# A change to a kernel

A Trainium2 kernel in raw Bass. Each change is traced through the code before it is run; then its result is given, and at the end why.

## The inputs

From the reference program:

~~~python
kernel_name = 'mk_conv_seq_d2_conv_nchw256_r4_748b8f'
~~~

The reference program's inputs, by name, type and shape:

~~~text
x: float32 [4, 64, 32, 32]
L0_conv_W_value: float32 [64, 64]
L0_conv_b_value: float32 [64]
L0_conv_W_off: float32 [64, 64]
L0_conv_b_off: float32 [64]
L0_conv_W_attn: float32 [64, 32]
L0_conv_b_attn: float32 [32]
L0_conv_W_out: float32 [64, 64]
L0_conv_b_out: float32 [64]
L1_conv_move0_bias: float32 [1, 64, 1, 1]
L1_conv_conv_w: float32 [64, 64, 3, 3]
L1_conv_bn_gamma: float32 [64]
L1_conv_bn_beta: float32 [64]
L1_conv_move1_bias: float32 [1, 64, 1, 1]
L1_conv_prelu_a: float32 [64]
L1_conv_move2_bias: float32 [1, 64, 1, 1]
~~~

## The kernel

This version passes the check below.

~~~python
from contextlib import ExitStack
import numpy as np
import concourse.bass as bass
from concourse import mybir
F32 = mybir.dt.float32
BF16 = mybir.dt.bfloat16
I32 = mybir.dt.int32
ALU = mybir.AluOpType
ACT = mybir.ActivationFunctionType
AX = mybir.AxisListType
B, C, H, W = 4, 64, 32, 32
HEADS, POINTS = 8, 4
HD = C // HEADS
HP = HEADS * POINTS
NQ = H * W
PAIR = 2
G = B // PAIR
P = PAIR * C
YH = 2
RH = H // YH
HALF = RH * W
NCH = HALF // P
TAPS = 4
NT = TAPS * TAPS
TAP0 = -2
VECTOR_LINES = (2, 3)
GPSIMD_ROWS = (0, 1, 2)
GPSIMD_PAIRS = (0, 1)
VP = H + TAPS
HW = W // 2
SEG = HW + TAPS - 1
CP = W + 2
K = 3
BN_EPS = 1e-5
p_bv, p_bo, p_move0, p_gamma, p_beta, p_move1, p_prelu, p_move2 = range(8)
p_off = 8
p_att = p_off + 2
NPRM = p_att + HP
def constants():
    j = np.arange(W)
    second = (j >= W // 2).astype(np.float64)
    pos = np.linspace(0.0, 1.0, W) * W - 0.5 - j - second
    sel = np.zeros((P, G, P), np.float32)
    for g in range(G):
        for i in range(PAIR):
            for h in range(HEADS):
                row = g * C + i * HP + h * POINTS
                sel[row:row + POINTS, g, i * C + h * HD:i * C + (h + 1) * HD] = 1.0
    eye = np.eye(C)
    avg = np.block([[eye, eye], [eye, eye]]) * 0.5
    diff = np.block([[eye, -eye], [-eye, eye]]) * 0.5
    rows = [pos, j + second, -j, [-(TAP0 + k) for k in range(TAPS)], [0.5, -1.5]]
    rows = np.tile(np.concatenate(rows)[None], (P, 1))
    return np.concatenate([rows, sel.reshape(P, G * P), np.eye(P), avg, diff], 1).astype(np.float32)
c_pos, c_abs, c_neg = 0, W, 2 * W
c_tap = 3 * W
c_mid = c_tap + TAPS
c_sel = c_mid + 2
c_eye = c_sel + G * P
c_avg = c_eye + P
c_dif = c_avg + P
NCONST = c_dif + P
def deformable_attention_then_binary_conv(nc, x, const, w_in, w_out, params, w_conv, w_abs, out):
    ctx = ExitStack()
    with ctx:
        def sb(name, shape, dt=F32):
            return ctx.enter_context(nc.sbuf_tensor(name, shape, dt))
        def sem(name):
            return ctx.enter_context(nc.semaphore(name))
        xs = sb("xs", [P, G, NQ])
        cst = sb("cst", [P, NCONST])
        win = sb("win", [P, 3 * PAIR * HP + P])
        wp = win[:, 0:3 * PAIR * HP].rearrange("p (k n) -> p k n", k=3)
        wv = win[:, 3 * PAIR * HP:]
        wo = sb("wo", [P, P])
        ones = sb("ones", [P, P])
        top_ones = sb("top_ones", [P, P])
        prm = sb("prm", [P, NPRM])
        wcf = sb("wcf", [P, K * K * C])
        wab = sb("wab", [P, K * K * C])
        wcb = sb("wcb", [P, K * K, P], BF16)
        vpad = sb("vpad", [P, G, VP, 2, SEG])
        u = sb("u", [P, 2, YH, HALF])
        tab = sb("tab", [P, 3, HALF])
        hat = sb("hat", [P, 2, 2 * TAPS, HALF])
        ay = sb("ay", [P, 2, TAPS, HALF])
        lsub = sb("lsub", [P, YH, HALF])
        ex = sb("ex", [P, YH, HALF])
        prob = sb("prob", [P, YH, HALF])
        lmax = sb("lmax", [P, YH, HALF // POINTS])
        lsum = sb("lsum", [P, YH, HALF // POINTS])
        lrec = sb("lrec", [P, YH, HALF // POINTS])
        a = sb("a", [P, TAPS, HALF])
        PR = 8
        prod = sb("prod", [P, PR, G, HALF])
        sum2 = sb("sum2", [P, 2, 2, G, HALF])
        sum4 = sb("sum4", [P, 2, G, HALF])
        sum8 = sb("sum8", [P, G, HALF])
        over = sb("over", [P, 2 * YH])
        overt = sb("overt", [P, 2, HALF])
        overs = sb("overs", [P, 2, HALF])
        flag = sb("flag", [1, 2])
        flagi = sb("flagi", [1, 1], I32)
        x1 = sb("x1", [P, G, NQ])
        sg = sb("sg", [P, G, CP, CP], BF16)
        wabs = sb("wabs", [P, K * K * C])
        bns = sb("bns", [P, G * YH, 6])
        mv = sb("mv", [P, 2])
        st = sb("st", [P, 16])
        spare = prod[:].rearrange("p r g n -> p (r g n)")
        def share(i, n, of=spare):
            return of[:, i * NQ:(i + n) * NQ]
        zz, zr, zq, res = (share(2 * i, 2).rearrange("p (g n) -> p g n", g=G) for i in range(4))
        gxy = share(0, 2).rearrange("p (d n) -> p d n", d=2)
        gt = share(2, 2).rearrange("p (d n) -> p d n", d=2)
        gatt, gay, ga = share(4, 1), share(5, 1), share(6, 1)
        gacc = share(0, 2, sum2[:].rearrange("p m j g n -> p (m j g n)")).rearrange("p (g n) -> p g n", g=G)
        banks = [ctx.enter_context(nc.psum_tensor(f"banks{i}", [P, G, HALF], F32)) for i in range(4)]
        bank = [banks[i // 2][:, i % 2, :] for i in range(8)]
        ps_out = [[bank[0], bank[1]], [bank[2], bank[3]]]
        ps_w = [banks[2], banks[3]]
        ps_y = [[bank[0], bank[1]], [bank[6], bank[7]]]
        ps_v = [[bank[0], bank[1]], [bank[7], bank[3]]]
        ps_off = [[bank[4], bank[5]], [bank[0], bank[1]]]
        ps_log = [bank[6], bank[3]]
        ps_att = [bank[2], bank[3]]
        ps_flag = bank[2]
        s_x = [sem(f"x_in{yh}") for yh in range(YH)]
        s_cst = sem("const_in")
        s_win = sem("weights_in")
        s_prm = sem("params_in")
        s_late = sem("late_weights_in")
        s_zero = sem("memsets_done")
        s_first = sem("first_row_set")
        s_off = sem("offsets_ready")
        s_log = sem("logits_ready")
        s_v = sem("values_ready")
        s_vp = sem("upper_values_stored")
        s_vlow = sem("lower_values_stored")
        s_u = sem("positions_ready")
        s_abs = sem("abs_ready")
        s_hat = sem("hats_ready")
        s_exp = sem("exp_ready")
        s_max = sem("max_ready")
        s_sub = sem("sub_ready")
        s_sum = sem("sums_ready")
        s_rec = sem("recips_ready")
        s_prob = sem("probs_ready")
        s_att = sem("probs_turned")
        s_ay = sem("ay_ready")
        s_a = sem("tap_weights_ready")
        s_ap = sem("last_tap_weights_ready")
        s_w = sem("spread_ready")
        s_p = sem("products_ready")
        s_s2 = sem("pair_sums_ready")
        s_s4 = sem("row_sums_ready")
        s_s8 = sem("two_rows_sums_ready")
        s_o = sem("projected")
        s_ov1 = sem("over_abs")
        s_ov = sem("over_ready")
        s_last = sem("last_pair_sums_ready")
        s_seven = sem("row_6_and_pair_ready")
        s_fps = sem("flag_summed")
        s_f1 = sem("flag_steps")
        s_flag = sem("flag_ready")
        s_x1 = sem("x1_ready")
        s_sg = sem("signs_ready")
        s_wc = sem("conv_weights_ready")
        s_wab = sem("abs_weights_ready")
        s_pre = sem("bn_constants")
        s_y = sem("conv_ready")
        s_bns = sem("bn_stats_done")
        s_mv = sem("bn_aggregated")
        s_pair = sem("bn_paired")
        s_st = sem("bn_steps")
        s_sd = sem("bn_root")
        s_k = sem("bn_scale_ready")
        s_z = sem("z_ready")
        s_r = sem("relu_ready")
        s_q = sem("line_ready")
        s_l = sem("vector_line_ready")
        s_res = sem("result_ready")
        s_done = sem("stored")
        s_ga = sem("g_weights_ready")
        s_gw = sem("g_spread_ready")
        s_gt = sem("g_probs_turned")
        s_gd = sem("g_steps")
        s_gc = sem("g_accumulated")
        s_go = sem("g_projected")
        s_gx = sem("g_x1_ready")
        s_gs = sem("g_signs_ready")
        def chunk(t, g, yh):
            return t[:, g, yh * HALF:(yh + 1) * HALF]
        def rows(ap):
            return ap.rearrange("p (y x) -> p y x", x=W)
        def along(ap, d):
            n = ap.shape[1]
            return ap.unsqueeze(1).to_broadcast([P, RH, n]) if d == 0 else ap.unsqueeze(2).to_broadcast([P, n, W])
        def sel_of(g):
            return cst[:, c_sel + g * P:c_sel + (g + 1) * P]
        def v_window(g, yh, ky, kx):
            y0 = yh * RH + ky + yh
            return vpad[:, g, y0:y0 + RH, :, kx:kx + HW].rearrange("p g y a x -> p g (y a) x")
        def values_of(g, yh):
            y0 = yh * RH - TAP0
            r = vpad[:, g, y0:y0 + RH, 0, -TAP0:]
            return bass.AP(r.tensor, r.offset, [r.ap[0], [2 * SEG, RH], [SEG + TAP0, 2], [1, HW + 1]])
        def both_halves(ap):
            r = rows(ap)
            return bass.AP(r.tensor, r.offset, [r.ap[0], [W, RH], [HW - 1, 2], [1, HW + 1]])
        def by_half_row(ap):
            return ap.rearrange("p g (n x) -> p g n x", x=HW)
        def is_gpsimds(t):
            return t % TAPS == TAPS - 1 and t // TAPS in GPSIMD_ROWS
        def weights_done(t):
            return sum(is_gpsimds(n) == is_gpsimds(t) for n in range(t + 1))
        def products_done(t, g):
            n = NT * YH - 2
            return t + 1 if t < n else n + 2 * (t - n) + g + 1
        block = ctx.enter_context(nc.Block())
        @block.sync
        def _(sp):
            for yh in range(YH):
                for g in range(G):
                    src = x[PAIR * g:PAIR * (g + 1)].rearrange("b c h w -> (b c) (h w)")
                    sp.dma_start(chunk(xs, g, yh), src[:, yh * HALF:(yh + 1) * HALF]).then_inc(s_x[yh], 16)
                if yh == 0:
                    sp.dma_start(cst[:], const).then_inc(s_cst, 16)
            sp.dma_start(wo[:], w_out).then_inc(s_late, 16)
            sp.dma_start(wcf[:], w_conv).then_inc(s_late, 16)
            sp.dma_start(wab[:], w_abs).then_inc(s_late, 16)
            n = 0
            for yh in range(YH):
                for g in range(G):
                    n += 1
                    sp.wait_ge(s_res, n)
                    dst = out[PAIR * g:PAIR * (g + 1)].rearrange("b c h w -> (b c) (h w)")
                    sp.dma_start(dst[:, yh * HALF:(yh + 1) * HALF], chunk(res, g, yh)).then_inc(s_done, 16)
            sp.wait_ge(s_done, 16 * G * YH)
        @block.tensor
        def _(pe):
            def offsets(yh):
                for d in range(2):
                    for g in range(G):
                        mm = pe.matmul(ps_off[yh][d][g * C:(g + 1) * C, :], wp[:, d, :], chunk(xs, g, yh), start=True, stop=True)
                    mm.then_inc(s_off, 1)
            def logits_bias(yh):
                pe.matmul(ps_log[yh][:], top_ones[:], prm[:, p_att:p_att + HP].unsqueeze(1).to_broadcast([P, HALF // HP, HP]),
                          start=True, stop=False, skip_group_check=True)
            def logits(yh):
                for n in range(NCH):
                    for g in range(G):
                        at = n * P + g * C
                        q = yh * HALF + n * P
                        mm = pe.matmul(ps_log[yh][:, at:at + C], xs[:, g, q:q + P], wp[:, 2, :], start=False,
                                       stop=(n == NCH - 1 and g == G - 1), skip_group_check=True)
                mm.then_inc(s_log, 1)
            def values(yh):
                for g in range(G):
                    pe.matmul(ps_v[yh][g][:], wv, chunk(xs, g, yh), start=True, stop=True).then_inc(s_v, 1)
            def turn(yh):
                pe.wait_ge(s_prob, yh + 1)
                for n in range(NCH):
                    mm = pe.transpose(ps_att[yh][:, n * P:(n + 1) * P], prob[:, yh, n * P:(n + 1) * P], cst[:, c_eye:c_eye + P])
                mm.then_inc(s_att, 1)
            def spread(t):
                pe.wait_ge(s_ap if is_gpsimds(t) else s_a, weights_done(t))
                if t >= 2:
                    pe.wait_ge(s_p, products_done(t - 2, G - 1))
                for g in range(G):
                    pe.matmul(ps_w[t % 2][:, g, :], sel_of(g), a[:, t % TAPS, :], start=True, stop=True).then_inc(s_w, 1)
            def project_two_rows(j):
                yh = j // 2
                pe.wait_ge(s_s8, j + 1)
                if j == 0:
                    pe.wait_ge(s_late, 48)
                    pe.wait_ge(s_u, 4)
                if j == 2:
                    pe.wait_ge(s_ay, 2 * TAPS)
                    pe.wait_ge(s_f1, 1)
                for g in range(G):
                    mm = pe.matmul(ps_out[yh][g][:], wo[:], sum8[:, g, :], start=(j != 1), stop=(j == 1))
                mm.then_inc(s_o, 1)
            def project_last(j):
                for g in range(G):
                    if j == 0:
                        pe.wait_ge(s_seven, g + 1)
                        pe.matmul(ps_out[1][g][:], wo[:], sum4[:, 1, g, :], start=False, stop=False)
                    else:
                        pe.wait_ge(s_last, G + g + 1)
                        pe.matmul(ps_out[1][g][:], wo[:], sum2[:, 1, 1, g, :], start=False, stop=True).then_inc(s_o, 1)
            def convolve_row(yh, g, ky, first_row, last_row):
                for kx in range(K):
                    y0 = yh * RH + first_row + ky
                    mm = pe.matmul(ps_y[yh][g][:, first_row * W:last_row * W], wcb[:, ky * K + kx, :],
                                   sg[:, g, y0:y0 + last_row - first_row, kx:kx + W], start=(ky == 0 and kx == 0),
                                   stop=(ky == K - 1 and kx == K - 1 and last_row == RH), skip_group_check=True)
                return mm
            def convolve_above(g, ky):
                convolve_row(0, g, ky, 0, RH if ky < K - 1 else RH - 1)
            def convolve_rest(g):
                convolve_row(0, g, 2, RH - 1, RH).then_inc(s_y, 1)
                for ky in range(K):
                    mm = convolve_row(1, g, ky, 0, RH)
                mm.then_inc(s_y, 1)
            pe.wait_ge(s_zero, 1)
            for n in range(2):
                pe.matmul(bank[5][:], ones[:], ones[:].unsqueeze(1).to_broadcast([P, HALF // P, P]), start=True, stop=True)
            pe.wait_ge(s_first, 2)
            pe.wait_ge(s_prm, 16)
            logits_bias(0)
            pe.wait_ge(s_win, 16)
            pe.wait_ge(s_x[0], 32)
            logits(0)
            offsets(0)
            pe.wait_ge(s_x[1], 32)
            values(0)
            pe.wait_ge(s_cst, 16)
            turn(0)
            values(1)
            for t in range(NT * YH):
                if t == 0:
                    pe.wait_ge(s_u, 2)
                if t == 1:
                    pe.wait_ge(s_sub, 1)
                    pe.wait_ge(s_vlow, 2)
                spread(t)
                if t == 2:
                    logits_bias(1)
                    logits(1)
                if t == 3:
                    pe.wait_ge(s_vp, 2)
                    offsets(1)
                if t == 11:
                    turn(1)
                if t == 14:
                    pe.wait_ge(s_ov, 4)
                    pe.wait_ge(s_ay, TAPS)
                    pe.matmul(ps_flag[0:1, 0:4], ones[:, 0:1], over[:], start=True, stop=True).then_inc(s_fps, 1)
                if t in (18, 25, 30):
                    project_two_rows((18, 25, 30).index(t))
                if t == 29:
                    pe.wait_ge(s_wc, 2)
                    pe.wait_ge(s_sg, 2)
                    for ky in range(K):
                        convolve_above(0, ky)
            project_last(0)
            convolve_above(1, 0)
            project_last(1)
            convolve_above(1, 1)
            convolve_above(1, 2)
            pe.wait_ge(s_flag, 1)
            beyond = pe.value_load(flagi[0:1, 0:1], min_val=0, max_val=1)
            with pe.If(beyond > 0):
                pe.wait_ge(s_x1, 4)
                for n in range(2 * NCH):
                    mm = pe.transpose(bank[n // NCH][:, (n % NCH) * P:(n % NCH + 1) * P],
                                      prob[:, n // NCH, (n % NCH) * P:(n % NCH + 1) * P], cst[:, c_eye:c_eye + P])
                mm.then_inc(s_gt, 1)
                with pe.Fori(0, NQ) as key:
                    pe.wait_ge(s_ga, key + 1)
                    for g in range(G):
                        for yh in range(YH):
                            mm = pe.matmul(bank[4 + 2 * yh + g][:], sel_of(g), ga[:, yh * HALF:(yh + 1) * HALF],
                                           start=True, stop=True)
                    mm.then_inc(s_gw, 1)
                pe.wait_ge(s_gc, 1)
                for yh in range(YH):
                    for g in range(G):
                        mm = pe.matmul(ps_out[yh][g][:], wo[:], chunk(gacc, g, yh), start=True, stop=True)
                mm.then_inc(s_go, 1)
                pe.wait_ge(s_gs, 4)
                for g in range(G):
                    for ky in range(K):
                        convolve_above(g, ky)
            pe.end_ifs()
            pe.wait_ge(s_p, products_done(NT * YH - 1, G - 1))
            for g in range(G):
                pe.wait_ge(s_sg, 3 + g)
                convolve_rest(g)
            pe.wait_ge(s_mv, 1)
            pe.matmul(bank[4][:, 0:2], cst[:, c_avg:c_avg + P], mv[:, 0:2], start=True, stop=True)
            pe.matmul(bank[4][:, 2:3], cst[:, c_dif:c_dif + P], mv[:, 0:1], start=True, stop=True,
                      skip_group_check=True).then_inc(s_pair, 1)
        @block.scalar
        def _(act):
            act.dma_start(prm[:], params).then_inc(s_prm, 16)
            act.dma_start(win[:], w_in).then_inc(s_win, 16)
            order = [(0, 0, 0), (0, 1, 0), (0, 0, 1), (0, 0, 2), (0, 0, 3), (0, 1, 1), (0, 1, 2), (0, 1, 3)]
            order += [(1, d, k) for d in range(2) for k in range(TAPS)]
            def distance(n):
                yh, d, k = order[n]
                act.wait_ge(s_u, 2 * yh + d + 1)
                if n >= 3:
                    act.wait_ge(s_hat, n - 2)
                nc.scalar.activation(tab[:, n % 3, :], u[:, d, yh, :], ACT.Abs, bias=cst[:, c_tap + k:c_tap + k + 1]).then_inc(s_abs, 1)
            def hats(first, last):
                distance(first)
                for n in range(first, last):
                    if n + 1 < last:
                        distance(n + 1)
                    yh, d, k = order[n]
                    act.wait_ge(s_abs, n + 1)
                    nc.scalar.activation(hat[:, yh, d * TAPS + k, :], tab[:, n % 3, :], ACT.Relu, bias=1.0, scale=-1.0).then_inc(s_hat, 1)
            act.wait_ge(s_sub, 1)
            nc.scalar.activation(ex[:, 0, :], lsub[:, 0, :], ACT.Exp).then_inc(s_exp, 1)
            act.wait_ge(s_cst, 16)
            hats(0, 1)
            hats(1, 2)
            act.wait_ge(s_prm, 16)
            act.wait_ge(s_zero, 2)
            for g in range(G):
                act.wait_ge(s_v, g + 1)
                nc.scalar.activation(values_of(g, 0), both_halves(ps_v[0][g][:]), ACT.Identity,
                                     bias=prm[:, p_bv:p_bv + 1]).then_inc(s_vp, 1)
            hats(2, 8)
            act.wait_ge(s_sub, 2)
            nc.scalar.activation(ex[:, 1, :], lsub[:, 1, :], ACT.Exp).then_inc(s_exp, 1)
            hats(8, 16)
            for n in range(2 * YH):
                yh, d = divmod(n, 2)
                if n >= 2:
                    act.wait_ge(s_ov, n - 1)
                nc.scalar.activation(overt[:, n % 2, :], u[:, d, yh, :], ACT.Abs, bias=cst[:, c_mid:c_mid + 1]).then_inc(s_ov1, 1)
                act.wait_ge(s_ov1, n + 1)
                nc.scalar.activation(overs[:, n % 2, :], overt[:, n % 2, :], ACT.Relu, bias=cst[:, c_mid + 1:c_mid + 2],
                                     accum_out=over[:, n:n + 1]).then_inc(s_ov, 1)
            act.wait_ge(s_late, 48)
            act.wait_ge(s_zero, 3)
            for i in range(PAIR):
                at = slice(i * C, (i + 1) * C)
                nc.scalar.activation(wcb[at, :, at], wcf[at, :].rearrange("p (k c) -> p k c", k=K * K), ACT.Sign).then_inc(s_wc, 1)
            nc.scalar.activation(wabs[:], wab[:], ACT.Abs, accum_out=st[:, 0:1]).then_inc(s_wab, 1)
            act.wait_ge(s_wab, 1)
            nc.scalar.activation(st[:, 1:2], st[:, 0:1], ACT.Identity, scale=1.0 / (K * K * C)).then_inc(s_pre, 1)
            nc.scalar.activation(st[:, 4:5], prm[:, p_beta:p_beta + 1], ACT.Identity, bias=prm[:, p_move1:p_move1 + 1]).then_inc(s_pre, 1)
            nc.scalar.activation(st[:, 5:6], prm[:, p_prelu:p_prelu + 1], ACT.Identity, scale=-1.0, bias=1.0).then_inc(s_pre, 1)
            act.wait_ge(s_pre, 1)
            nc.scalar.activation(st[:, 2:3], st[:, 1:2], ACT.Identity, scale=st[:, 1:2]).then_inc(s_pre, 1)
            nc.scalar.activation(st[:, 3:4], prm[:, p_gamma:p_gamma + 1], ACT.Identity, scale=st[:, 1:2]).then_inc(s_pre, 1)
            act.wait_ge(s_zero, 4)
            def signs(wait_on, done):
                for n in range(G * YH):
                    yh, g = divmod(n, G)
                    act.wait_ge(wait_on, n + 1)
                    nc.scalar.activation(sg[:, g, 1 + yh * RH:1 + (yh + 1) * RH, 1:1 + W], rows(chunk(x1, g, yh)), ACT.Sign,
                                         bias=prm[:, p_move0:p_move0 + 1]).then_inc(done, 1)
            signs(s_x1, s_sg)
            act.wait_ge(s_flag, 1)
            beyond = act.value_load(flagi[0:1, 0:1], min_val=0, max_val=1)
            with act.If(beyond > 0):
                signs(s_gx, s_gs)
            act.end_ifs()
            nc.scalar.activation(st[:, 14:15], ones[:, 0:1], ACT.Sqrt)
            act.wait_ge(s_st, 3)
            nc.scalar.activation(st[:, 8:9], st[:, 7:8], ACT.Sqrt).then_inc(s_sd, 1)
            act.wait_ge(s_k, 3)
            for n in range(G * YH):
                yh, g = divmod(n, G)
                act.wait_ge(s_z, n + 1)
                nc.scalar.activation(chunk(zr, g, yh), chunk(zz, g, yh), ACT.Relu, bias=st[:, 12:13]).then_inc(s_r, 1)
                if n not in VECTOR_LINES:
                    nc.scalar.activation(chunk(zq, g, yh), chunk(zz, g, yh), ACT.Identity, bias=st[:, 13:14],
                                         scale=prm[:, p_prelu:p_prelu + 1]).then_inc(s_q, 1)
        @block.gpsimd
        def _(pool):
            pool.memset(ones[:], 1.0).then_inc(s_zero, 1)
            pool.memset(vpad[:].rearrange("p g y a x -> p (g y a x)"), 0.0).then_inc(s_zero, 1)
            pool.memset(wcb[:].rearrange("p k c -> p (k c)"), 0.0).then_inc(s_zero, 1)
            pool.memset(sg[:].rearrange("p g y x -> p (g y x)"), 0.0).then_inc(s_zero, 1)
            def last_weight(m):
                if m not in GPSIMD_ROWS:
                    return
                yh, ky = divmod(m, TAPS)
                pool.wait_ge(s_ay, m + 1)
                pool.wait_ge(s_hat, 5 if yh == 0 else 12)
                if m >= 1:
                    pool.wait_ge(s_w, 2 * TAPS * m)
                pool.tensor_tensor(a[:, TAPS - 1, :], ay[:, yh, ky, :], hat[:, yh, TAPS - 1, :], ALU.mult).then_inc(s_ap, 1)
            last_weight(0)
            for m in range(TAPS * YH - 1):
                for j in range(2):
                    t = TAPS * m + 2 * j
                    pool.wait_ge(s_p, products_done(t + 1, G - 1))
                    if m >= 2:
                        pool.wait_ge(s_s4, m - 1)
                    pool.tensor_tensor(sum2[:, m % 2, j], prod[:, t % PR], prod[:, (t + 1) % PR], ALU.add).then_inc(s_s2, 1)
                last_weight(m + 1)
                pool.wait_ge(s_s2, 2 * m + 2)
                if m >= 2:
                    pool.wait_ge(s_s8, m // 2)
                pool.tensor_tensor(sum4[:, m % 2], sum2[:, m % 2, 0], sum2[:, m % 2, 1], ALU.add).then_inc(s_s4, 1)
                if m % 2 and m // 2 in GPSIMD_PAIRS:
                    if m > 1:
                        pool.wait_ge(s_o, m // 2)
                    pool.wait_ge(s_s4, m + 1)
                    pool.tensor_tensor(sum8[:], sum4[:, 0], sum4[:, 1], ALU.add).then_inc(s_s8, 1)
        @block.vector
        def _(dve):
            def positions(yh, d):
                dve.wait_ge(s_off, 2 * yh + d + 1)
                at = cst[:, c_pos:c_pos + W] if d == 0 else cst[:, c_pos + yh * RH:c_pos + (yh + 1) * RH]
                nc.vector.scalar_tensor_tensor(out=rows(u[:, d, yh, :]), in0=rows(ps_off[yh][d][:]),
                                               scalar=prm[:, p_off + d:p_off + d + 1], in1=along(at, d), op0=ALU.add,
                                               op1=ALU.add).then_inc(s_u, 1)
            def grouped(ap):
                return ap.rearrange("p (n k) -> p n k", k=POINTS)
            def spread_points(ap):
                return ap.unsqueeze(2).to_broadcast([P, HALF // POINTS, POINTS])
            def softmax_head(yh):
                dve.wait_ge(s_log, yh + 1)
                nc.vector.tensor_reduce(lmax[:, yh, :], grouped(ps_log[yh][:]), AX.X, ALU.max).then_inc(s_max, 1)
                dve.wait_ge(s_max, yh + 1)
                nc.vector.tensor_tensor(grouped(lsub[:, yh, :]), grouped(ps_log[yh][:]), spread_points(lmax[:, yh, :]),
                                        ALU.subtract).then_inc(s_sub, 1)
            def softmax_sum(yh):
                dve.wait_ge(s_exp, yh + 1)
                nc.vector.tensor_reduce(lsum[:, yh, :], grouped(ex[:, yh, :]), AX.X, ALU.add).then_inc(s_sum, 1)
            def softmax_recip(yh):
                dve.wait_ge(s_sum, yh + 1)
                nc.vector.reciprocal(lrec[:, yh, :], lsum[:, yh, :]).then_inc(s_rec, 1)
            def softmax_scale(yh):
                dve.wait_ge(s_rec, yh + 1)
                nc.vector.tensor_tensor(grouped(prob[:, yh, :]), grouped(ex[:, yh, :]), spread_points(lrec[:, yh, :]),
                                        ALU.mult).then_inc(s_prob, 1)
            def store_lower_values():
                dve.wait_ge(s_zero, 2)
                for g in range(G):
                    dve.wait_ge(s_v, G + g + 1)
                    nc.vector.tensor_scalar(values_of(g, 1), both_halves(ps_v[1][g][:]), prm[:, p_bv:p_bv + 1], None,
                                            ALU.add).then_inc(s_vlow, 1)
            def attend(yh, ky):
                dve.wait_ge(s_att, yh + 1)
                dve.wait_ge(s_hat, (2 if ky == 0 else 5 + ky) if yh == 0 else 13 + ky)
                nc.vector.tensor_tensor(ay[:, yh, ky, :], ps_att[yh][:], hat[:, yh, TAPS + ky, :], ALU.mult).then_inc(s_ay, 1)
            def weight(t):
                if is_gpsimds(t):
                    return
                yh, k = divmod(t, NT)
                ky, kx = divmod(k, TAPS)
                dve.wait_ge(s_ay, yh * TAPS + ky + 1)
                dve.wait_ge(s_hat, (1 if kx == 0 else 2 + kx) if yh == 0 else 9 + kx)
                if t >= TAPS:
                    dve.wait_ge(s_w, 2 * (t - TAPS + 1))
                nc.vector.tensor_tensor(a[:, t % TAPS, :], ay[:, yh, ky, :], hat[:, yh, kx, :], ALU.mult).then_inc(s_a, 1)
            def product(t):
                yh, k = divmod(t, NT)
                ky, kx = divmod(k, TAPS)
                if t == 0:
                    dve.wait_ge(s_vp, 2)
                    dve.wait_ge(s_vlow, 2)
                if t >= PR:
                    dve.wait_ge(s_s2, (t - PR) // 2 + 1)
                both = slice(0, G)
                for g in ([both] if t < NT * YH - 2 else [slice(g, g + 1) for g in range(G)]):
                    dve.wait_ge(s_w, 2 * t + g.stop)
                    nc.vector.tensor_tensor(by_half_row(prod[:, t % PR, g, :]), by_half_row(ps_w[t % 2][:, g, :]),
                                            v_window(g, yh, ky, kx), ALU.mult).then_inc(s_p, 1)
            def residual_of(yh, g, done):
                nc.vector.scalar_tensor_tensor(out=chunk(x1, g, yh), in0=ps_out[yh][g][:], scalar=prm[:, p_bo:p_bo + 1],
                                               in1=chunk(xs, g, yh), op0=ALU.add, op1=ALU.add).then_inc(done, 1)
            def residual(yh, done):
                for g in range(G):
                    residual_of(yh, g, done)
            def two_rows(j):
                dve.wait_ge(s_s4, 2 * j + 2)
                if j:
                    dve.wait_ge(s_o, j)
                nc.vector.tensor_tensor(sum8[:], sum4[:, 0], sum4[:, 1], ALU.add).then_inc(s_s8, 1)
            def last_pair(j):
                m = TAPS * YH - 1
                dve.wait_ge(s_s4, m - 1)
                for g in range(G):
                    t = TAPS * m + 2 * j
                    dve.wait_ge(s_p, products_done(t + 1, g))
                    nc.vector.tensor_tensor(sum2[:, 1, j, g, :], prod[:, t % PR, g, :], prod[:, (t + 1) % PR, g, :],
                                            ALU.add).then_inc(s_last, 1)
            def row_6_and_pair():
                dve.wait_ge(s_s4, TAPS * YH - 1)
                for g in range(G):
                    dve.wait_ge(s_last, g + 1)
                    nc.vector.tensor_tensor(sum4[:, 1, g, :], sum4[:, 0, g, :], sum2[:, 1, 0, g, :], ALU.add).then_inc(s_seven, 1)
            nc.vector.memset(top_ones[:], 0.0).then_inc(s_first, 1)
            dve.wait_ge(s_first, 1)
            nc.vector.memset(top_ones[0:1, :], 1.0).then_inc(s_first, 1)
            softmax_head(0)
            dve.wait_ge(s_cst, 16)
            dve.wait_ge(s_prm, 16)
            positions(0, 0)
            softmax_sum(0)
            softmax_recip(0)
            positions(0, 1)
            softmax_scale(0)
            attend(0, 0)
            weight(0)
            store_lower_values()
            weight(1)
            for t in range(NT * YH):
                if t % TAPS == 2 and t + 2 < NT * YH:
                    attend(*divmod((t + 2) // TAPS, TAPS))
                if t == 3:
                    softmax_head(1)
                if t == 4:
                    positions(1, 0)
                    positions(1, 1)
                if t == 6:
                    softmax_sum(1)
                if t == 7:
                    softmax_recip(1)
                if t == 8:
                    softmax_scale(1)
                if t == 17:
                    dve.wait_ge(s_fps, 1)
                    nc.vector.reduce_sum(flag[:, 0:1], ps_flag[0:1, 0:4], AX.X).then_inc(s_f1, 1)
                if t == 19:
                    dve.wait_ge(s_f1, 1)
                    nc.vector.tensor_scalar(flagi[:], flag[:, 0:1], 0.0, None, ALU.is_gt).then_inc(s_flag, 1)
                if t + 2 < NT * YH:
                    weight(t + 2)
                product(t)
                if t == 27:
                    dve.wait_ge(s_o, 2)
                    residual(0, s_x1)
                if t in (12, 20, 28) and (t - 12) // 8 not in GPSIMD_PAIRS:
                    two_rows((t - 12) // 8)
                if t == NT * YH - 2:
                    last_pair(0)
                    row_6_and_pair()
            last_pair(1)
            for g in range(G):
                dve.wait_ge(s_o, 4 + g)
                residual_of(1, g, s_x1)
            beyond = dve.value_load(flagi[0:1, 0:1], min_val=0, max_val=1)
            with dve.If(beyond > 0):
                dve.wait_ge(s_gt, 1)
                for yh in range(YH):
                    nc.vector.tensor_copy(gatt[:, yh * HALF:(yh + 1) * HALF], bank[yh][:]).then_inc(s_gd, 1)
                    for d in range(2):
                        at = cst[:, c_abs:c_abs + W] if d == 0 else cst[:, c_abs + yh * RH:c_abs + (yh + 1) * RH]
                        nc.vector.tensor_tensor(rows(gxy[:, d, yh * HALF:(yh + 1) * HALF]), rows(u[:, d, yh, :]), along(at, d),
                                                ALU.add).then_inc(s_gd, 1)
                nc.vector.memset(gacc[:].rearrange("p g n -> p (g n)"), 0.0).then_inc(s_gd, 1)
                def general_hat(axis, key, times, into, base, done):
                    dve.wait_ge(s_gd, base)
                    nc.vector.tensor_scalar(gt[:, 0, :], gxy[:, axis, :], cst[:, bass.ds(c_neg + key, 1)], 1.0, ALU.add,
                                            ALU.add).then_inc(s_gd, 1)
                    dve.wait_ge(s_gd, base + 1)
                    nc.vector.tensor_scalar(gt[:, 1, :], gt[:, 0, :], -1.0, 2.0, ALU.mult, ALU.add).then_inc(s_gd, 1)
                    dve.wait_ge(s_gd, base + 2)
                    nc.vector.tensor_tensor(gt[:, 0, :], gt[:, 0, :], gt[:, 1, :], ALU.min).then_inc(s_gd, 1)
                    dve.wait_ge(s_gd, base + 3)
                    nc.vector.scalar_tensor_tensor(out=into, in0=gt[:, 0, :], scalar=0.0, in1=times, op0=ALU.max,
                                                   op1=ALU.mult).then_inc(done, 1)
                SETUP, PER_Y, PER_X = 7, 4, 3 + G * YH
                with dve.Fori(0, H) as key_y:
                    at_y = SETUP + key_y * (PER_Y + PER_X * W)
                    general_hat(1, key_y, gatt, gay, at_y, s_gd)
                    for half in range(2):
                        with dve.Fori(0, HW) as key_x:
                            at_x = at_y + PER_Y + PER_X * HW * half + PER_X * key_x
                            general_hat(0, half * HW + key_x, gay, ga, at_x, s_ga)
                            dve.wait_ge(s_gw, W * key_y + half * HW + 1 + key_x)
                            for g in range(G):
                                first = (2 * -TAP0) * SEG + -TAP0 + half * (SEG - 1)
                                value = vpad[:, g].rearrange("p y a x -> p (y a x)")[
                                    :, bass.ds(key_y * (2 * SEG) + key_x + first, 1)]
                                for yh in range(YH):
                                    nc.vector.scalar_tensor_tensor(out=chunk(gacc, g, yh), in0=bank[4 + 2 * yh + g][:], scalar=value,
                                                                   in1=chunk(gacc, g, yh), op0=ALU.mult,
                                                                   op1=ALU.add).then_inc(s_gd, 1)
                dve.wait_ge(s_gd, SETUP + H * (PER_Y + PER_X * W))
                dve.sem_inc(s_gc, 1)
                dve.wait_ge(s_go, 1)
                dve.wait_ge(s_sg, 4)
                for yh in range(YH):
                    residual(yh, s_gx)
            dve.end_ifs()
            for n in range(G * YH):
                g, yh = divmod(n, YH)
                dve.wait_ge(s_y, n + 1)
                nc.vector.bn_stats(bns[:, n, :], ps_y[yh][g][:]).then_inc(s_bns, 1)
            dve.wait_ge(s_bns, G * YH)
            nc.vector.bn_aggr(mv[:], bns[:].rearrange("p n s -> p (n s)")).then_inc(s_mv, 1)
            dve.wait_ge(s_pair, 1)
            nc.vector.tensor_copy(st[:, 9:12], bank[4][:, 0:3]).then_inc(s_st, 1)
            dve.wait_ge(s_st, 1)
            dve.wait_ge(s_pre, 5)
            nc.vector.scalar_tensor_tensor(out=st[:, 6:7], in0=st[:, 11:12], scalar=st[:, 11:12], in1=st[:, 10:11], op0=ALU.mult,
                                           op1=ALU.add).then_inc(s_st, 1)
            dve.wait_ge(s_st, 2)
            nc.vector.tensor_scalar(st[:, 7:8], st[:, 6:7], st[:, 2:3], BN_EPS, ALU.mult, ALU.add).then_inc(s_st, 1)
            dve.wait_ge(s_sd, 1)
            nc.vector.reciprocal(st[:, 6:7], st[:, 8:9]).then_inc(s_st, 1)
            dve.wait_ge(s_st, 4)
            nc.vector.scalar_tensor_tensor(out=st[:, 8:9], in0=st[:, 6:7], scalar=st[:, 6:7], in1=st[:, 7:8], op0=ALU.mult,
                                           op1=ALU.mult).then_inc(s_st, 1)
            dve.wait_ge(s_st, 5)
            nc.vector.tensor_scalar(st[:, 11:12], st[:, 8:9], -0.5, 1.5, ALU.mult, ALU.add).then_inc(s_st, 1)
            dve.wait_ge(s_st, 6)
            nc.vector.scalar_tensor_tensor(out=st[:, 10:11], in0=st[:, 11:12], scalar=st[:, 6:7], in1=st[:, 3:4], op0=ALU.mult,
                                           op1=ALU.mult).then_inc(s_k, 1)
            dve.wait_ge(s_k, 1)
            nc.vector.scalar_tensor_tensor(out=st[:, 12:13], in0=st[:, 9:10], scalar=st[:, 10:11], in1=st[:, 4:5], op0=ALU.mult,
                                           op1=ALU.subtract, reverse1=True).then_inc(s_k, 1)
            dve.wait_ge(s_k, 2)
            nc.vector.tensor_scalar(st[:, 13:14], st[:, 12:13], prm[:, p_prelu:p_prelu + 1], prm[:, p_move2:p_move2 + 1], ALU.mult, ALU.add).then_inc(s_k, 1)
            def scaled(n):
                yh, g = divmod(n, G)
                nc.vector.scalar_tensor_tensor(out=chunk(zz, g, yh), in0=ps_y[yh][g][:], scalar=st[:, 10:11], in1=chunk(x1, g, yh),
                                               op0=ALU.mult, op1=ALU.add).then_inc(s_z, 1)
            def line(n):
                yh, g = divmod(n, G)
                dve.wait_ge(s_z, n + 1)
                nc.vector.tensor_scalar(chunk(zq, g, yh), chunk(zz, g, yh), prm[:, p_prelu:p_prelu + 1], st[:, 13:14], ALU.mult,
                                        ALU.add).then_inc(s_l, 1)
            def prelu(n):
                yh, g = divmod(n, G)
                dve.wait_ge(s_r, n + 1)
                if n in VECTOR_LINES:
                    dve.wait_ge(s_l, VECTOR_LINES.index(n) + 1)
                else:
                    dve.wait_ge(s_q, n + 1)
                nc.vector.scalar_tensor_tensor(out=chunk(res, g, yh), in0=chunk(zr, g, yh), scalar=st[:, 5:6], in1=chunk(zq, g, yh),
                                               op0=ALU.mult, op1=ALU.add).then_inc(s_res, 1)
            scaled(0)
            scaled(1)
            scaled(2)
            scaled(3)
            prelu(0)
            line(2)
            prelu(1)
            line(3)
            prelu(2)
            prelu(3)
def kernel(**inputs):
    import concourse.bacc as _bacc
    from concourse.bass_utils import run_bass_kernel_spmd as _run
    def get(name):
        return np.ascontiguousarray(inputs[name])
    def blocks(w):
        out = np.zeros((P, w.shape[1] * PAIR), w.dtype)
        for i in range(PAIR):
            out[i * w.shape[0]:(i + 1) * w.shape[0], i * w.shape[1]:(i + 1) * w.shape[1]] = w
        return out
    w_off = get("L0_conv_W_off").reshape(C, HP, 2)
    w_proj = np.stack([blocks(w_off[:, :, 0]), blocks(w_off[:, :, 1]), blocks(get("L0_conv_W_attn"))], 1)
    conv_w = get("L1_conv_conv_w")
    params = [get(n).reshape(C) for n in ("L0_conv_b_value", "L0_conv_b_out", "L1_conv_move0_bias", "L1_conv_bn_gamma",
                                          "L1_conv_bn_beta", "L1_conv_move1_bias", "L1_conv_prelu_a", "L1_conv_move2_bias")]
    arrays = {
        "x": get("x"),
        "const": constants(),
        "w_in": np.concatenate([w_proj.reshape(P, -1), blocks(get("L0_conv_W_value"))], 1),
        "w_out": blocks(get("L0_conv_W_out")),
        "params": np.concatenate([np.tile(np.stack(params, 1), (PAIR, 1)), np.tile(get("L0_conv_b_off").reshape(HP, 2), (B, 1)),
                                  np.tile(get("L0_conv_b_attn").reshape(1, HP), (P, 1))], 1),
        "w_conv": np.tile(conv_w.transpose(1, 2, 3, 0).reshape(C, K * K * C), (PAIR, 1)),
        "w_abs": np.tile(conv_w.reshape(C, C * K * K), (PAIR, 1)),
    }
    arrays = {n + "_dram": np.ascontiguousarray(v) for n, v in arrays.items()}
    nc = _bacc.Bacc("TRN2", target_bir_lowering=False, num_devices=1)
    args = [nc.dram_tensor(n, v.shape, F32, kind="ExternalInput").ap() for n, v in arrays.items()]
    args.append(nc.dram_tensor("out_dram", (B, C, H, W), F32, kind="ExternalOutput").ap())
    deformable_attention_then_binary_conv(nc, *args)
    r = _run(nc, [arrays], core_ids=[0])
    return r.results[0]["out_dram"]
~~~

## The check

Each version is built for the chip and then run in the instruction-level simulator with its race detector on. The run must end, and the outputs must be finite and agree with the reference within bounds. A version can fail by a data race, a semaphore race, a deadlock, NaN or inf, wrong values, a read of memory that it has not written, or a refusal by the build. The simulator fills memory that was never written with NaN and refuses most reads of bytes that still belong to an earlier tile.

## Change 1, to the kernel above

~~~diff
--- before.py
+++ after.py
@@ -90,7 +90,7 @@
         lmax = sb("lmax", [P, YH, HALF // POINTS])
         lsum = sb("lsum", [P, YH, HALF // POINTS])
         lrec = sb("lrec", [P, YH, HALF // POINTS])
-        a = sb("a", [P, TAPS, HALF])
+        a = sb("a", [P, 2, TAPS, HALF])
         PR = 8
         prod = sb("prod", [P, PR, G, HALF])
         sum2 = sb("sum2", [P, 2, 2, G, HALF])
@@ -213,7 +213,10 @@
         def is_gpsimds(t):
             return t % TAPS == TAPS - 1 and t // TAPS in GPSIMD_ROWS
         def weights_done(t):
-            return sum(is_gpsimds(n) == is_gpsimds(t) for n in range(t + 1))
+            row = t // TAPS
+            if is_gpsimds(t):
+                return sum(m in GPSIMD_ROWS for m in range(row + 1))
+            return t + 1 if row == 0 else TAPS - (0 in GPSIMD_ROWS) + row
         def products_done(t, g):
             n = NT * YH - 2
             return t + 1 if t < n else n + 2 * (t - n) + g + 1
@@ -268,7 +271,7 @@
                 if t >= 2:
                     pe.wait_ge(s_p, products_done(t - 2, G - 1))
                 for g in range(G):
-                    pe.matmul(ps_w[t % 2][:, g, :], sel_of(g), a[:, t % TAPS, :], start=True, stop=True).then_inc(s_w, 1)
+                    pe.matmul(ps_w[t % 2][:, g, :], sel_of(g), a[:, t // TAPS % 2, t % TAPS, :], start=True, stop=True).then_inc(s_w, 1)
             def project_two_rows(j):
                 yh = j // 2
                 pe.wait_ge(s_s8, j + 1)
@@ -331,7 +334,7 @@
                 if t == 3:
                     pe.wait_ge(s_vp, 2)
                     offsets(1)
-                if t == 11:
+                if t == 10:
                     turn(1)
                 if t == 14:
                     pe.wait_ge(s_ov, 4)
@@ -474,9 +477,9 @@
                 yh, ky = divmod(m, TAPS)
                 pool.wait_ge(s_ay, m + 1)
                 pool.wait_ge(s_hat, 5 if yh == 0 else 12)
-                if m >= 1:
-                    pool.wait_ge(s_w, 2 * TAPS * m)
-                pool.tensor_tensor(a[:, TAPS - 1, :], ay[:, yh, ky, :], hat[:, yh, TAPS - 1, :], ALU.mult).then_inc(s_ap, 1)
+                if m >= 2:
+                    pool.wait_ge(s_w, 2 * TAPS * (m - 1))
+                pool.tensor_tensor(a[:, m % 2, TAPS - 1, :], ay[:, yh, ky, :], hat[:, yh, TAPS - 1, :], ALU.mult).then_inc(s_ap, 1)
             last_weight(0)
             for m in range(TAPS * YH - 1):
                 for j in range(2):
@@ -534,15 +537,18 @@
                 dve.wait_ge(s_hat, (2 if ky == 0 else 5 + ky) if yh == 0 else 13 + ky)
                 nc.vector.tensor_tensor(ay[:, yh, ky, :], ps_att[yh][:], hat[:, yh, TAPS + ky, :], ALU.mult).then_inc(s_ay, 1)
             def weight(t):
-                if is_gpsimds(t):
-                    return
-                yh, k = divmod(t, NT)
-                ky, kx = divmod(k, TAPS)
-                dve.wait_ge(s_ay, yh * TAPS + ky + 1)
-                dve.wait_ge(s_hat, (1 if kx == 0 else 2 + kx) if yh == 0 else 9 + kx)
-                if t >= TAPS:
-                    dve.wait_ge(s_w, 2 * (t - TAPS + 1))
-                nc.vector.tensor_tensor(a[:, t % TAPS, :], ay[:, yh, ky, :], hat[:, yh, kx, :], ALU.mult).then_inc(s_a, 1)
+                dve.wait_ge(s_ay, 1)
+                dve.wait_ge(s_hat, 1 if t == 0 else 2 + t)
+                nc.vector.tensor_tensor(a[:, 0, t, :], ay[:, 0, 0, :], hat[:, 0, t, :], ALU.mult).then_inc(s_a, 1)
+            def weights(m):
+                yh, ky = divmod(m, TAPS)
+                n = TAPS - (m in GPSIMD_ROWS)
+                dve.wait_ge(s_ay, m + 1)
+                dve.wait_ge(s_hat, 1 + n if yh == 0 else 8 + n)
+                if m >= 2:
+                    dve.wait_ge(s_w, 2 * TAPS * (m - 1))
+                nc.vector.tensor_tensor(a[:, m % 2, 0:n, :], ay[:, yh, ky, :].unsqueeze(1).to_broadcast([P, n, HALF]),
+                                        hat[:, yh, 0:n, :], ALU.mult).then_inc(s_a, 1)
             def product(t):
                 yh, k = divmod(t, NT)
                 ky, kx = divmod(k, TAPS)
@@ -596,8 +602,9 @@
             store_lower_values()
             weight(1)
             for t in range(NT * YH):
-                if t % TAPS == 2 and t + 2 < NT * YH:
-                    attend(*divmod((t + 2) // TAPS, TAPS))
+                m = t // TAPS + 1
+                if t % TAPS == 1 and m < TAPS * YH:
+                    attend(*divmod(m, TAPS))
                 if t == 3:
                     softmax_head(1)
                 if t == 4:
@@ -615,8 +622,10 @@
                 if t == 19:
                     dve.wait_ge(s_f1, 1)
                     nc.vector.tensor_scalar(flagi[:], flag[:, 0:1], 0.0, None, ALU.is_gt).then_inc(s_flag, 1)
-                if t + 2 < NT * YH:
-                    weight(t + 2)
+                if t == 0:
+                    weight(2)
+                if t % TAPS == 1 and m < TAPS * YH:
+                    weights(m)
                 product(t)
                 if t == 27:
                     dve.wait_ge(s_o, 2)
~~~

### Trace

1. The hunks in order.
- `a` grows from `[P, TAPS, HALF]` to `[P, 2, TAPS, HALF]`, with the second dimension indexed by row parity.
- `weights_done` is rewritten. It gives the thresholds on `s_a` and `s_ap`.
- `spread` reads `a[:, t // TAPS % 2, t % TAPS, :]`.
- `turn(1)`, which writes bank 3, moves from t=11 to t=10 on the tensor queue.
- `last_weight` on Pool writes `a[:, m % 2, TAPS - 1, :]` and waits for `s_w` 2·4·(m-1) from m=2.
- The vector engine's `weight(t)` now serves row 0 only. The new `weights(m)` writes 3 or 4 taps of a row in one instruction with one `s_a` increment.
- `attend` moves from t%4==2 to t%4==1.
- The calls become `weight(2)` at t=0 and `weights(m)` at t%4==1, with m = t//4+1.

2. Space. HALF=512, so `a` grows from 8192 to 16384 bytes per partition, and the total must be formed.
- xs 8192, cst 742·4=2968, win 1280, wo/ones/top_ones 1536, prm 168, wcf and wab 4608, wcb 2304: 21056.
- vpad 2·36·2·19·4=10944, u 8192, tab 6144, hat 32768, ay 16384: 95488.
- lsub/ex/prob 12288, lmax/lsum/lrec 3072, a 16384, prod 32768: 160000.
- sum2 16384, sum4 8192, sum8 4096, over 16, overt and overs 8192, flag and flagi 12: 196892.
- x1 8192, sg 4624, wabs 2304, bns 96, mv and st 72: 212180.

The Trainium skill's SBUF page gives about 208 KiB usable on trn2, which is about 212,800 bytes. That leaves about 600. Rounding each tensor to 32 bytes adds 140 (cst 8, prm 24, over 16, flag 24, flagi 28, sg 16, mv 24), giving 212320. The sum fits, with under 1 KiB to spare.

3. Do the `s_a` counts match? The vector engine issues `weight(0)`, `weight(1)`, `weight(2)`, so `s_a` is 3 after row 0. `weights(1)` makes 4, `weights(2)` 5, `weights(3)` 6, and `weights(7)` 10.
- `weights_done` gives 1, 2, 3 for t=0, 1, 2.
- For row r it gives 4-1+r: row 1 gives 4, row 3 gives 6, row 7 gives 10.
- t=15 is not Pool's (row 3), so it waits for `s_a` 6, and `weights(3)` has n=4 and writes slot 3.
- t=3, 7, 11 wait for `s_ap` 1, 2, 3, and Pool's three calls produce exactly these.

The counts agree. Each of these semaphores has one incrementing engine.

4. Are the hats ready? ACT's order is x0, y0, x1, x2, x3, y1, y2, y3, then x0..x3 and y0..y3 of the lower half.
- `weight(1)` waits for 3 and `weight(2)` for 4, which are x1 and x2.
- `weights(1)` waits for 1+3=4, enough for x0..x2.
- `weights(3)` waits for 5, enough for x3.
- `weights(4..7)` wait for 8+4=12, enough for lower x0..x3.
- Pool's wait for 5 covers x3 of the upper half.
- `attend(0,1)` waits for 6, which covers y1; `attend(1,0)` waits for 13, lower y0.

`weights(m)` also waits for `s_ay` m+1, incremented by the `attend` just before it. This same-engine read after write is therefore behind a semaphore, as the Trainium skill's Vector page requires.

5. Is any tap overwritten before it is read?
- `weights(1)` writes `a[:,1,0:3]` and `last_weight(1)` writes `a[:,1,3]`; both are virgin bytes, so needing no `s_w` wait is right.
- `weights(2)` overwrites row 0's half after `s_w` 8, that is spreads 0..3 with two increments each.
- `weights(3)` at t=9 waits for 16, spreads 0..7. Slot 3 there was Pool's row 1 value, read by spread(7), which itself waited for `s_ap` 2; the Pool write is ordered through PE.
- `weights(4)` waits for 24, spread(11), covering Pool's row 2 value.
- `weights(7)` waits for 48, spreads 0..23, and row 5 is taps 20..23.
- `last_weight(2)` waits for 8, which covers row 0's slot 3.

Row m=1 and row m=2 of Pool no longer touch the same bytes, and the disjoint columns 0:3 against 3 keep the two writers apart within a row.

6. Operands of `weights`: out `[P, n, 512]`, in0 a step-0 broadcast of `ay` over n, in1 `hat[:, yh, 0:n, :]`. All are fp32 in SBUF, start at partition 0, have equal shapes, and keep partitions in dim 0. One instruction names each output element once. The x hats are slots 0..3 of `hat`, and y hats start at TAPS, so the slice takes the right kind. This is legal, and values equal the old per-tap products.

7. Can the earlier `attend` and `weights` deadlock? At t=1 the vector queue waits for `s_hat` 6. ACT reaches it after `s_v` 1 and 2 and `s_u` 2, with no product needed. `s_vp` comes on the way. At t=5 `attend(0,2)` needs 7 and `weights(2)` needs `s_w` 8, while product(4) already needed 10. In general product(4m-4) waited for 8(m-1)+2, more than the new wait, so the new `s_w` wait never blocks. Does PE wait on something later? spread(4) wants `s_a` 4, given at t=1; spread(2) wants `s_a` 3 and product 0, both given at t=0. `s_ap` 2 for spread(7) needs Pool past products 0..3 only, plus `s_ay` 2 from t=1. No cycle appears.

8. `turn(1)` at t=10 and `attend(1,0)` at t=13. PE waits for `s_prob` 2, from `softmax_scale(1)` at vector t=8. spread(10) before it needs product 8 and `s_a` 5, so `s_prob` is near. Vector t=13 waits for `s_att` 2; spread(12) that product(12) used is issued after `turn(1)`, so this is met. With the turn left at 11 it would also have been met.

Is bank 3 free? Its earlier users are `ps_v[1][1]`, released by `s_vlow` 2 before spread(1), and `ps_log[1]`, whose last reader produced `lsub`, which leads through `s_sub` and ACT's exp to `s_prob`. The upper-half `attend(0,3)` at t=9 reads bank 2, a different bank. Bank 2 is next written by the flag matmul at t=14 behind `s_ay` 4, and bank 3 by `project_two_rows(2)` behind `s_ay` 8, given by t=25. Both close.

9. Removed waits. The old `s_w` waits in `weight` and Pool also ordered other buffers in passing. `product` keeps its own `s_w` and `s_s2` waits; Pool's sums keep `s_p`, `s_s4`, `s_s8`, `s_o`. `ps_w` reuse rests on `s_p` in `spread`. `ay` and `hat` are never rewritten. The loop variable `m` is shadowed by nothing used later, as `last_pair` sets its own. The last trips t=29..31 have m=8 and are excluded by `m < TAPS * YH`.

10. Weighing. No ordering, count, shape or bank fault was found. The riskiest access is `weights(3)` and `weights(4)` writing slot 3 over Pool's tap, closed by `dve.wait_ge(s_w, 2 * TAPS * (m - 1))`. The remaining risk is the SBUF total, about 212.3 KB of about 212,800 bytes, which should be accepted. The forecast is that the version passes.

Verdict before the run: it passes the check (chance of passing: 90 in 100).

### Result

The version passed the check.

## Why change 1 passed

A near version deadlocked:

~~~text
DeadlockException: Deadlock detected!
simulate(): machine quiescent with 12 timeline(s) still parked — deadlock:
  The program has branches, so an instruction said to be still to come may never run.
  Core 0: PE is stuck at I-134 (EventSemaphore, just before kernel.py:274): tap_weights_ready (Sem124) is 3 and must be >= 4. Everything found on this core that adds to it has run; DVE I-663 (TensorTensor, kernel.py:542) is the last in program order.
  Core 0: PL is stuck at I-567 (TensorTensor, kernel.py:490): products_ready (Sem127) is 4 and must be >= 6. DVE I-686 (TensorTensor, kernel.py:563) would add 1, but DVE is stuck at it; 29 more instructions would add to it.
[cut]
~~~

From that version to this one:

~~~diff
--- before.py
+++ after.py
@@ -625,5 +625,5 @@
                 if t == 0:
                     weight(2)
-                if t % TAPS == C and m < TAPS * YH:
+                if t % TAPS == 1 and m < TAPS * YH:
                     weights(m)
                 product(t)
~~~

The batched weights hold together because `weights(m)` supplies the one `s_a` increment per row that `weights_done` now expects. Row 0 gives three increments from `weight(0)`, `weight(1)` and `weight(2)`. For tap 4, `TAPS - (0 in GPSIMD_ROWS) + row` gives 4 - 1 + 1 = 4. The call under `if t % TAPS == 1 and m < TAPS * YH:` supplies that fourth increment at t=1, before `product(1)`.

The near version tests `t % TAPS == C`. C is 64 and the remainder is at most 3, so `weights(m)` is never issued. Its message shows the result: `tap_weights_ready` is 3 and must be >= 4, and everything that adds to it has run. The tensor engine therefore stays before spread 4. `product(4)` needs `s_w` 10, so `s_p` stops at 4, and Pool waits for 6, which is `products_done(5, G - 1)`. That the parked DVE I-686 is `product(4)` is likely.

Reuse of the two halves of `a` is kept by `dve.wait_ge(s_w, 2 * TAPS * (m - 1))`. `weights(2)` waits for 8, the two increments of each of spreads 0 to 3. Pool's own `pool.wait_ge(s_w, 2 * TAPS * (m - 1))` does the same for slot 3. These rules come from the code, and the stuck counts from the message.

The trace in hindsight. The forecast was right. Step 3 decided it by matching `s_a` counts 3, 4, 5, 6 up to 10 with `weights_done`, and step 7 by placing the fourth increment at t=1. Step 5 closed the reuse of `a`. The space sum recounts to 212180 bytes, or 212320 with rounding; the pass shows that it fits, as far as the build goes. The near run supports step 7: without the t=1 call, spread 4 stays parked. Behaviour on a chip is not run.

To carry over. When several per-tap instructions are merged into one per row, recount the semaphore's increments against each consumer's threshold, and check that the call's loop condition can be true before the first consumer that needs it.
